# A change to a kernel

A Trainium2 kernel in Tile for eight cores. Each change is traced through the code before it is run; then its result is given, and at the end why.

## The inputs

From the reference program:

~~~python
kernel_name = 'mk_recurrent_d1_jaxref_r2_92911a'
~~~

The reference program's inputs, by name, type and shape, before any split over the cores:

~~~text
L0_attn_x: bfloat16 [4, 1024, 1024]
L0_attn_Wq: bfloat16 [1024, 1024]
L0_attn_Wk: bfloat16 [256, 1024]
L0_attn_Wv: bfloat16 [256, 1024]
L0_attn_Wo: bfloat16 [1024, 1024]
L0_ffn_in_gamma: bfloat16 [1024]
L0_ffn_in_beta: bfloat16 [1024]
L0_ffn_agg_w: bfloat16 [1024, 1024]
L0_ffn_agg_b: bfloat16 [1024]
L0_ffn_pn_gamma: bfloat16 [1024]
L0_ffn_pn_beta: bfloat16 [1024]
L0_ffn_d1_w: bfloat16 [1024, 4096]
L0_ffn_d1_b: bfloat16 [4096]
L0_ffn_d2_w: bfloat16 [4096, 1024]
L0_ffn_d2_b: bfloat16 [1024]
L0_ffn_bc_w: bfloat16 [1024, 1024]
L0_ffn_bc_b: bfloat16 [1024]
L0_ffn_gate_w: bfloat16 [1024, 1024]
L0_ffn_gate_b: bfloat16 [1024]
L0_ffn_out_gamma: bfloat16 [1024]
L0_ffn_out_beta: bfloat16 [1024]
~~~

## The kernel

This version passes the check below.

~~~python
import numpy as np
import concourse.bass as bass
import concourse.tile as tile
from concourse import mybir
from concourse.masks import make_identity
from concourse.libnrt import (
    PhysicalAddress,
    get_dma_mask_from_physical,
    logical_to_physical_core_id,
)
F32 = mybir.dt.float32
BF16 = mybir.dt.bfloat16
AF = mybir.ActivationFunctionType
OP = mybir.AluOpType
AX = mybir.AxisListType
ENG = mybir.EngineType
ALL8 = ("core_a", "core_b", "hbm")
GROUPS = [list(range(8))]
def input_shard_spec():
    return {
        "L0_attn_x": (("core_a", "core_b"), None, None),
        "L0_attn_Wq": ("hbm", None),
        "L0_attn_Wk": ("hbm", None),
        "L0_attn_Wv": ("hbm", None),
        "L0_attn_Wo": ("hbm", None),
        "L0_ffn_agg_w": (None, "hbm"),
        "L0_ffn_agg_b": ("hbm",),
        "L0_ffn_d1_w": (None, ALL8),
        "L0_ffn_d1_b": (ALL8,),
        "L0_ffn_d2_w": (ALL8, None),
        "L0_ffn_bc_w": (None, "hbm"),
        "L0_ffn_bc_b": ("hbm",),
        "L0_ffn_gate_w": (None, "hbm"),
        "L0_ffn_gate_b": ("hbm",),
        "L0_ffn_out_gamma": ("hbm",),
        "L0_ffn_out_beta": ("hbm",),
    }
def route(arm, rank):
    lg = arm.logical
    dst = logical_to_physical_core_id(lg - lg % 8 + rank, arm.node_id_4, trn_type="TRN2")
    pa = PhysicalAddress.from_phys(dst)
    return pa, get_dma_mask_from_physical(arm.pa.phys, dst)
def bits(mask):
    return bin(mask).count("1")
def pick(mask, n):
    out, got = 0, 0
    for e in range(16):
        if mask >> e & 1 and got < n:
            out |= 1 << e
            got += 1
    return out
def kernel(tc, ins, outs):
    nc = tc.nc
    out = outs[0]
    i = {k.replace("L0_attn_", "").replace("L0_ffn_", ""): v for k, v in ins.items()}
    i = {k: v[:] for k, v in i.items()}
    x = i["x"]
    x = x.rearrange("b t c -> (b t) c")
    V, S, G, T, SP = nc.vector, nc.scalar, nc.gpsimd, nc.tensor, nc.sync
    eye = nc.inline_tensor(
        np.repeat(np.repeat(np.eye(4, dtype=np.float32), 2, axis=0)[:, None, :], 128, axis=1), name="eye4"
    )
    gat = nc.dram_tensor("gat", [4, 1024, 1024], BF16)
    from contextlib import ExitStack
    with ExitStack() as es:
        pool = lambda name, bufs=1: es.enter_context(tc.sbuf_pool(name=name, bufs=bufs))
        const, work = pool("const"), pool("work", 2)
        pp = es.enter_context(tc.psum_pool(name="ps", bufs=1))
        NC = 4
        r_agg = const.tile([4, 8, 128], BF16, name="r_agg")
        r_d2 = [const.tile([32, 8, 128], BF16, name=f"r_d2_{k}") for k in range(4)]
        yo = [const.tile([128, 4, 256], BF16, name=f"yo{c}") for c in range(NC)]
        r_st = [const.tile([128, 2, 2], F32, name=f"r_st{c}") for c in range(NC)]
        cc = es.enter_context(
            tc.collective(
                replica_groups=GROUPS,
                shared_outs=[r_agg[:]] + [r[:] for r in r_d2] + [t[:] for t in yo] + [t[:] for t in r_st] + [gat[:]],
                sems=5 + 2 * NC + 8,
            )
        )
        s_agg, s_d2, s_st = cc.sems[0], cc.sems[1:5], cc.sems[5 : 5 + NC]
        s_y, s_out = cc.sems[5 + NC : 5 + 2 * NC], cc.sems[5 + 2 * NC : 13 + 2 * NC]
        pid = SP.partition_id()
        h = pid & 1
        xt = const.tile([128, 8, 1024], BF16, name="xt", tag="xt")
        xv = x.rearrange("(t p) c -> p t c", p=128)
        wq_n = const.tile([128, 4, 1024], BF16, name="wq_n", tag="natA")
        wk_n = const.tile([128, 1024], BF16, name="wk_n")
        wv_n = const.tile([128, 1024], BF16, name="wv_n")
        wo_n = const.tile([128, 4, 2, 512], BF16, name="wo_n")
        gw = const.tile([128, 8, 512], BF16, name="gw")
        aw = const.tile([128, 8, 512], BF16, name="aw", tag="natB")
        d1 = const.tile([128, 8, 512], BF16, name="d1")
        d2 = const.tile([128, 4, 1024], BF16, name="d2")
        bw = const.tile([128, 8, 512], BF16, name="bw")
        xh = const.tile([128, 8, 512], BF16, name="xh")
        kp = lambda w: w.rearrange("(k p) o -> p k o", p=128)
        gam = const.tile([128, 512], BF16, name="gam")
        bet = const.tile([128, 512], BF16, name="bet")
        rowv = lambda a: a.rearrange("(o f) -> o f", o=1)
        held = []
        def ld(o, in_):
            d = SP.dma_start(out=o, in_=in_)
            if held:
                tc.add_manual_dep(d.ins, held[0].ins.name, mybir.DependencyInfo(mybir.DependencyClass.Sync, mybir.DependencyReason.DATA), reason="keep the DMA queues short for the send")
            return d
        def load(o, in_, n):
            step = 8 // n
            for k in range(0, 8, step):
                ld(o[:, k : k + step], in_[:, k : k + step])
        def ld_x(t):
            ld(xt[:, t, :], xv[:, t, :])
        xr8 = const.tile([8, 128], BF16, name="xr8")
        ld(xr8[:], x[1023, :].rearrange("(k p) -> k p", p=128))
        load(aw[:], kp(i["agg_w"]), 4)
        ld_x(0)
        ld_x(1)
        ld(wk_n[:], i["Wk"])
        ld_x(2)
        ld_x(3)
        ld(wv_n[:], i["Wv"])
        wqv = i["Wq"].rearrange("(o p) c -> p o c", p=128)
        for o in range(4):
            ld(wq_n[:, o, :], wqv[:, o, :])
        def loads2():
            load(d1[:], kp(i["d1_w"]), 4)
            for o in range(4):
                ld(d2[:, o, :], kp(i["d2_w"])[:, o, :])
            for t in range(4, 8):
                ld_x(t)
        def loads3():
            load(gw[:], kp(i["gate_w"]), 4)
            load(bw[:], kp(i["bc_w"]), 4)
            ld(gb[:], rowv(i["gate_b"]))
            ld(bcb[:], rowv(i["bc_b"]))
            for t in range(0, 8, 2):
                ld(xh[:, t : t + 2, :], xv[:, t : t + 2, bass.ds(h * 512, 512)])
            ld(gam[:], rowv(i["out_gamma"]).broadcast_to([128, 512]))
            ld(bet[:], rowv(i["out_beta"]).broadcast_to([128, 512]))
            wov = i["Wo"].rearrange("(o p) c -> p o c", p=128)
            for o in range(0, 4, 2):
                ld(wo_n[:, o : o + 2, 0, :], wov[:, o : o + 2, bass.ds(h * 512, 512)])
                ld(wo_n[:, o : o + 2, 1, :], wov[:, o : o + 2, bass.ds(512 - h * 512, 512)])
        sel = const.tile([128, 4], F32, name="sel")
        SP.dma_start(out=sel[:], in_=eye[bass.ds(pid, 1), :, :].rearrange("o p f -> (o p) f"))
        prm = const.tile([48, 128], BF16, name="prm")
        row = 0
        at = {}
        for nm in ["in_gamma", "in_beta", "agg_b", "pn_gamma", "pn_beta", "d1_b", "d2_b"]:
            n = i[nm].shape[0] // 128
            S.dma_start(out=prm[row : row + n, :], in_=i[nm].rearrange("(k p) -> k p", p=128))
            at[nm] = (row, n)
            row += n
        gb = const.tile([1, 512], BF16, name="gb")
        bcb = const.tile([1, 512], BF16, name="bcb")
        rowv = lambda a: a.rearrange("(o f) -> o f", o=1)
        nh = const.tile([128, 8], F32, name="nh")
        V.memset(nh[:], -0.5)
        ident = const.tile([128, 128], BF16, name="ident")
        make_identity(nc, ident[:])
        inv_n = const.tile([128, 128], F32, name="inv_n")
        V.memset(inv_n[:], 1.0 / 1024)
        ones_b = const.tile([1, 128], BF16, name="ones_b")
        V.memset(ones_b[:], 1.0)
        m_band0 = const.tile([128, 128], BF16, name="m_band0")
        V.memset(m_band0[:], 1.0)
        G.affine_select(out=m_band0[:], in_=m_band0[:], pattern=[[-1, 128]], compare_op=OP.is_gt, fill=0.0, base=0, channel_multiplier=1)
        G.memset(m_band0[0:4, :], 1.0)
        def ps_s(shape, dt, name):
            return pp.tile(shape, dt, tag="S", bufs=2, name=name)
        def ps_acc(shape, dt, name):
            return pp.tile(shape, dt, tag="acc", bufs=2, name=name)
        def ps_mm(shape, dt, name):
            return pp.tile(shape, dt, tag="mm", bufs=1, name=name)
        alt = {"on": True, "k": 0}
        def ps_b(shape, dt, name):
            alt["k"] ^= 1
            return ps_acc(shape, dt, name) if alt["on"] and alt["k"] else ps_mm(shape, dt, name)
        def ps_ch(shape, dt, name):
            return pp.tile(shape, dt, tag="ch", bufs=1, name=name)
        prmT = const.tile([128, 48], F32, name="prmT")
        def params():
            ptp = ps_s([128, 48], BF16, "ptp")
            T.transpose(ptp[:], prm[:, :], ident[0:48, 0:48])
            V.tensor_copy(out=prmT[:], in_=ptp[:])
        P = lambda nm: prmT[:, at[nm][0] : at[nm][0] + at[nm][1]]
        perblk = lambda a, n: a.rearrange("p (k o) -> p k o", o=1).broadcast_to([128, a.shape[1], n])
        xnT = const.tile([128, 8, 1024], BF16, name="xnT")
        mr = const.tile([128, 8, 2], F32, name="mr")
        flip = [0]
        first_ops = []
        def evac(o, in_):
            flip[0] ^= 1
            if flip[0]:
                V.tensor_copy(out=o, in_=in_)
            else:
                S.copy(out=o, in_=in_)
        def ln_tile(t):
            st = work.tile([128, 2, 6], F32, name="st")
            for k in range(2):
                bn = V.bn_stats(out=st[:, k, :], in_=xt[:, t, k * 512 : k * 512 + 512])
                tc.add_manual_dep(bn.ins, first_ops[0].ins.name, mybir.DependencyInfo(mybir.DependencyClass.NoSync, mybir.DependencyReason.DATA), reason="the chain's start goes first")
            V.bn_aggr(out=mr[:, t, :], in_=st[:])
            V.tensor_scalar(out=mr[:, t, 1:2], in0=mr[:, t, 1:2], scalar1=1e-5, scalar2=None, op0=OP.add)
            G.tensor_tensor(out=mr[:, t, 1:2], in0=mr[:, t, 1:2], in1=nh[:, 0:1], op=OP.pow)
            xn_t = work.tile([128, 1024], BF16, name="xn_t")
            V.tensor_scalar(out=xn_t[:], in0=xt[:, t, :], scalar1=mr[:, t, 0:1], scalar2=mr[:, t, 1:2], op0=OP.subtract, op1=OP.mult)
            ps = ps_s([128, 8, 128], BF16, "tps")
            for k in range(8):
                T.transpose(ps[:, k, :], xn_t[:, k * 128 : k * 128 + 128], ident[:])
            S.copy(out=xnT[:, :, t * 128 : t * 128 + 128], in_=ps[:])
        def w_tr(src, dst):
            ps = ps_s([128, 8, 128], BF16, "tps")
            for k in range(8):
                T.transpose(ps[:, k, :], src(k), ident[:])
            evac(dst, ps[:])
        wkT = const.tile([128, 8, 128], BF16, name="wkT")
        wvT = const.tile([128, 8, 128], BF16, name="wvT")
        wqT = const.tile([128, 8, 4, 2, 64], BF16, name="wqT")
        woT = const.tile([128, 2, 4, 512], BF16, name="woT")
        th2 = const.tile([128, 2, 8, 4], F32, name="th2")
        th = th2[:, 0]
        def chain_ln(t2, n, dst, eps, twice=False):
            V.tensor_tensor(out=t2[:, 1], in0=t2[:, 0], in1=t2[:, 0], op=OP.mult)
            ps = ps_ch([128, 16 * n], F32, "cps")
            T.matmul(ps[:], lhsT=inv_n[:], rhs=t2.rearrange("p a k b -> p (a k b)"), start=True, stop=True)
            sm = work.tile([128, 2, n], F32, name=f"sm_{n}")
            V.tensor_reduce(out=sm[:], in_=ps[:].rearrange("p (a k b) -> p a b k", a=2, k=8), axis=AX.X, op=OP.add)
            m2 = work.tile([128, n], F32, name=f"m2_{n}")
            V.tensor_tensor(out=m2[:], in0=sm[:, 0], in1=sm[:, 0], op=OP.mult)
            if twice:
                V.tensor_tensor(out=m2[:], in0=sm[:, 1], in1=m2[:], op=OP.subtract)
                V.tensor_scalar(out=m2[:], in0=m2[:], scalar1=1.0 + eps[1], scalar2=eps[0] * eps[1], op0=OP.mult, op1=OP.add)
            else:
                V.scalar_tensor_tensor(out=m2[:], in0=sm[:, 1], scalar=eps, in1=m2[:], op0=OP.add, op1=OP.subtract)
            G.tensor_tensor(out=m2[:], in0=m2[:], in1=nh[:, 0:n], op=OP.pow)
            V.tensor_tensor(out=dst, in0=t2[:, 0], in1=sm[:, 0].rearrange("p (o b) -> p o b", o=1).broadcast_to([128, 8, n]), op=OP.subtract)
            return m2
        chain = []
        def stage(gap, cost):
            return lambda f: chain.append((gap, cost, f))
        def stats_mm(t2, n):
            V.tensor_tensor(out=t2[:, 1], in0=t2[:, 0], in1=t2[:, 0], op=OP.mult)
            ps = ps_ch([128, 16 * n], F32, "cps")
            T.matmul(ps[:], lhsT=inv_n[:], rhs=t2.rearrange("p a k b -> p (a k b)"), start=True, stop=True)
            sm = work.tile([128, 2, n], F32, name=f"sm_{n}")
            V.tensor_reduce(out=sm[:], in_=ps[:].rearrange("p (a k b) -> p a b k", a=2, k=8), axis=AX.X, op=OP.add)
            m2 = work.tile([128, n], F32, name=f"m2_{n}")
            V.tensor_tensor(out=m2[:], in0=sm[:, 0], in1=sm[:, 0], op=OP.mult)
            return sm, m2
        bcol = lambda a, k: a.rearrange("p (o b) -> p o b", o=1).broadcast_to([128, k, a.shape[1]])
        xl2 = const.tile([128, 2, 8, 1], F32, name="xl2")
        xz = const.tile([128, 8, 1], F32, name="xz")
        xln = const.tile([128, 8, 1], BF16, name="xln")
        identf = const.tile([128, 128], F32, name="identf")
        G.tensor_copy(out=identf[:], in_=ident[:])
        @stage(0.0, 0.1)
        def _():
            xps = ps_ch([128, 8], BF16, "xps")
            T.transpose(xps[:], xr8[:], ident[0:8, 0:8])
            V.tensor_copy(out=xl2[:, 0, :, 0], in_=xps[:])
        @stage(0.6, 0.2)
        def _():
            sm, m2 = stats_mm(xl2[:], 1)
            V.tensor_tensor(out=m2[:], in0=sm[:, 1], in1=m2[:], op=OP.subtract)
            V.tensor_scalar(out=m2[:], in0=m2[:], scalar1=1.0 + 1e-6, scalar2=1e-11, op0=OP.mult, op1=OP.add)
            G.tensor_tensor(out=m2[:], in0=m2[:], in1=nh[:, 0:1], op=OP.pow)
            V.tensor_tensor(out=xz[:], in0=xl2[:, 0], in1=bcol(sm[:, 0], 8), op=OP.subtract)
            params()
            V.scalar_tensor_tensor(out=xz[:], in0=xz[:], scalar=m2[:, 0:1], in1=perblk(P("in_gamma"), 1), op0=OP.mult, op1=OP.mult)
            first_ops.append(V.tensor_tensor(out=xln[:], in0=xz[:], in1=perblk(P("in_beta"), 1), op=OP.add))
        asb = const.tile([128, 4], F32, name="asb")
        @stage(1.6, 0.8)
        def _():
            aps = ps_ch([128, 4], F32, "aps")
            for m in range(4):
                for k in range(8):
                    T.matmul(aps[:, m : m + 1], lhsT=aw[:, k, m * 128 : m * 128 + 128], rhs=xln[:, k, :], start=k == 0, stop=k == 7)
            V.tensor_tensor(out=asb[:], in0=aps[:], in1=P("agg_b"), op=OP.add)
        atb = const.tile([4, 128], BF16, name="atb")
        @stage(0.4, 0.3)
        def _():
            ats = ps_ch([4, 128], F32, "ats")
            T.transpose(ats[:], asb[:], identf[:])
            V.tensor_copy(out=atb[:], in_=ats[:])
            inc = cc.remote_dma_broadcast_einops(r_agg[:], atb[:], remote_sem=s_agg, repeat="R p f -> S p R f")
            held[:] = [cc.last_trigger]
            loads2()
            held[:] = []
            cc.wait_inc(s_agg, inc, acquire=[r_agg[:]])
        pnb = const.tile([128, 8], BF16, name="pnb")
        d1b = const.tile([128, 4], F32, name="d1b")
        @stage(4.5, 0.3)
        def _():
            tps = ps_ch([128, 8, 4], F32, "thp")
            for r in range(8):
                T.matmul(tps[:, r, :], lhsT=r_agg[:, r, :], rhs=ident[0:4, 0:4], start=True, stop=True)
            V.tensor_copy(
                out=th.rearrange("p (h m) b -> p h m b", h=2),
                in_=tps[:].rearrange("p (b h) m -> p h m b", h=2),
            )
        def chain_step(step):
            tz = work.tile([128, 8, 4], F32, name="tzc")
            tT = work.tile([128, 8, 4], BF16, name="tT")
            rstd = []
            @stage(1.2, 0.25)
            def _():
                sm, m2 = stats_mm(th2[:], 4)
                V.tensor_tensor(out=tz[:], in0=th, in1=bcol(sm[:, 0], 8), op=OP.subtract)
                V.tensor_tensor(out=tT[:], in0=tz[:], in1=perblk(P("pn_gamma"), 4), op=OP.mult)
                V.scalar_tensor_tensor(out=m2[:], in0=sm[:, 1], scalar=1e-6, in1=m2[:], op0=OP.add, op1=OP.subtract)
                G.tensor_tensor(out=m2[:], in0=m2[:], in1=nh[:, 0:4], op=OP.pow)
                V.tensor_tensor(out=th, in0=th, in1=perblk(P("d2_b"), 4), op=OP.add)
                rstd.append(m2)
            if step == 0:
                @stage(0.3, 0.8)
                def _():
                    V.tensor_copy(out=pnb[:], in_=P("pn_beta"))
                    fps = ps_s([128, 4], F32, "fps")
                    for m in range(4):
                        for k in range(8):
                            T.matmul(fps[:, m : m + 1], lhsT=d1[:, k, m * 128 : m * 128 + 128], rhs=pnb[:, k : k + 1], start=k == 0, stop=k == 7)
                    V.tensor_tensor(out=d1b[:], in0=fps[:], in1=P("d1_b"), op=OP.add)
            hg = work.tile([128, 4, 4], BF16, name="hg")
            @stage(1.6, 0.8)
            def _():
                hps = ps_ch([128, 4, 4], F32, "hps")
                for m in range(4):
                    for k in range(8):
                        T.matmul(hps[:, m, :], lhsT=d1[:, k, m * 128 : m * 128 + 128], rhs=tT[:, k, :], start=k == 0, stop=k == 7)
                hs = work.tile([128, 4, 4], F32, name="hs")
                V.tensor_tensor(out=hs[:], in0=hps[:], in1=bcol(rstd[0][:], 4), op=OP.mult)
                V.tensor_tensor(out=hs[:], in0=hs[:], in1=perblk(d1b[:], 4), op=OP.add)
                S.activation(out=hg[:], in_=hs[:], func=AF.Gelu)
            ob = work.tile([32, 128], BF16, name="ob")
            o32 = work.tile([128, 32], BF16, name="o32")
            @stage(2.5, 0.8)
            def _():
                ops = ps_ch([128, 8, 4], F32, "ops")
                for n in range(8):
                    for m in range(4):
                        T.matmul(ops[:, n, :], lhsT=d2[:, m, n * 128 : n * 128 + 128], rhs=hg[:, m, :], start=m == 0, stop=m == 3)
                V.tensor_copy(out=o32[:], in_=ops[:].rearrange("p n b -> p (n b)"))
            @stage(0.5, 0.1)
            def _():
                tp2 = ps_ch([32, 128], BF16, "tp2")
                T.transpose(tp2[:], o32[:], ident[:])
                V.tensor_copy(out=ob[:], in_=tp2[:])
                inc = cc.remote_dma_broadcast_einops(r_d2[step][:], ob[:], remote_sem=s_d2[step], repeat="R p f -> S p R f")
                if step == 0:
                    held[:] = [cc.last_trigger]
                    loads3()
                    held[:] = []
                cc.wait_inc(s_d2[step], inc, acquire=[r_d2[step][:]])
            @stage(4.3, 0.3)
            def _():
                rps = ps_ch([128, 8, 4], F32, "rps")
                for r in range(8):
                    T.matmul(rps[:].rearrange("p n b -> p (n b)"), lhsT=r_d2[step][:, r, :], rhs=ident[0:32, 0:32], start=r == 0, stop=r == 7)
                V.tensor_tensor(out=th, in0=rps[:], in1=th, op=OP.add)
        for step in range(4):
            chain_step(step)
        BCh = const.tile([128, 512], BF16, name="BCh")
        @stage(1.3, 2.4)
        def _():
            tsel = const.tile([128, 8, 4], F32, name="tsel")
            V.tensor_tensor(out=tsel[:], in0=th, in1=sel[:].rearrange("p (o b) -> p o b", o=1).broadcast_to([128, 8, 4]), op=OP.mult)
            town = const.tile([128, 8], F32, name="town")
            V.tensor_reduce(out=town[:], in_=tsel[:], axis=AX.X, op=OP.add)
            trep = const.tile([128, 8, 128], BF16, name="trep")
            V.tensor_copy(out=trep[:], in_=perblk(town[:], 128))
            bps = ps_ch([128, 512], F32, "bps")
            for k in range(8):
                T.matmul(bps[:], lhsT=trep[:, k, :], rhs=bw[:, k, :], start=k == 0, stop=False)
            T.matmul(bps[:], lhsT=ones_b[:], rhs=bcb[:], start=False, stop=True)
            V.tensor_scalar(out=BCh[:], in0=bps[:], scalar1=0.5, scalar2=None, op0=OP.mult)
            clock["bc"] = True
        kT = const.tile([128, 1024], BF16, name="kT")
        qT = const.tile([128, 4, 1024], BF16, name="qT")
        va = const.tile([128, 8, 2, 65], BF16, name="va")
        G.memset(va[:], 1.0)
        vs = const.tile([128, 2, 65], BF16, name="vs")
        G.memset(vs[:], 0.0)
        def parts(alloc, mms, done, cost):
            st = {}
            def unit(j):
                if j == 0:
                    st["ps"] = alloc()
                for f in mms[j : j + 3]:
                    f(st["ps"])
                if j + 3 >= len(mms):
                    done(st["ps"])
            return [(cost * min(3, len(mms) - j), lambda j=j: unit(j)) for j in range(0, len(mms), 3)]
        def proj_k(c):
            return parts(
                lambda: ps_b([128, 512], F32, "kps"),
                [lambda ps, k=k: T.matmul(ps[:], lhsT=wkT[:, k, :], rhs=xnT[:, k, c * 512 : c * 512 + 512], start=k == 0, stop=k == 7) for k in range(8)],
                lambda ps: S.copy(out=kT[:, c * 512 : c * 512 + 512], in_=ps[:]), 0.27)
        def proj_v(c):
            def mm(ps, t):
                for k in range(8):
                    T.matmul(ps[:, t], lhsT=xnT[:, k, (c * 4 + t) * 128 : (c * 4 + t) * 128 + 128], rhs=wvT[:, k, :], start=k == 0, stop=k == 7)
            def done(ps):
                S.copy(out=va[:, c * 4 : c * 4 + 4, :, 0:64], in_=ps[:])
                if c == 0:
                    G.tensor_copy(out=vs[0:4], in_=va[0:4, 0])
            return parts(lambda: ps_b([128, 4, 2, 64], F32, "vps"), [lambda ps, t=t: mm(ps, t) for t in range(4)], done, 0.5)
        def proj_q(c, o):
            return parts(
                lambda: ps_b([128, 512], F32, "qps"),
                [lambda ps, k=k: T.matmul(ps[:], lhsT=wqT[:, k, o, :, :].rearrange("p a d -> p (a d)"), rhs=xnT[:, k, c * 512 : c * 512 + 512], start=k == 0, stop=k == 7) for k in range(8)],
                lambda ps: evac(qT[:, o, c * 512 : c * 512 + 512], ps[:]), 0.27)
        def wq_tr(ob):
            ps = ps_s([128, 8, 128], BF16, "tps")
            for k in range(8):
                T.transpose(ps[:, k, :], wq_n[:, ob, k * 128 : k * 128 + 128], ident[:])
            o0, half = (2 * ob) % 4, ob // 2
            evac(wqT[:, :, o0 : o0 + 2, half, :], ps[:].rearrange("p k (a d) -> p k a d", a=2))
        yn = [const.tile([128, 2, 4, 128], BF16, name=f"yn{c}") for c in range(NC)]
        yT = [const.tile([128, 4, 256], BF16, name=f"yT{c}") for c in range(NC)]
        rl = const.tile([128, NC, 4, 4], F32, name="rl")
        def segments(c):
            t0 = 2 * c
            seg = []
            for kb in range(max(0, t0 - 4), t0 + 2):
                qs = [t for t in (t0, t0 + 1) if kb <= t <= kb + 4]
                seg.append((kb, qs[0], len(qs), False))
            qs = [t for t in (t0, t0 + 1) if t >= 5]
            if qs:
                seg.append((0, qs[0], len(qs), True))
            seg.sort(key=lambda s: -s[2])
            groups = []
            for s in seg:
                for g in groups:
                    if sum(x[2] for x in g) + s[2] <= 4:
                        g.append(s)
                        break
                else:
                    groups.append([s])
            return groups
        def attention(c, o):
            groups = segments(c)
            left = [sum(1 for g in groups for s in g if s[1] <= t < s[1] + s[2]) for t in (2 * c, 2 * c + 1)]
            st = {"begun": False}
            units = []
            def scores(grp):
                n = sum(s[2] for s in grp) * 128
                sc = ps_s([128, 2, 512], F32, "sc")
                pos = 0
                for kb, t0, nt, sink in grp:
                    for e in range(2):
                        T.matmul(sc[:, e, pos : pos + nt * 128], lhsT=kT[e * 64 : e * 64 + 64, kb * 128 : kb * 128 + 128], rhs=qT[e * 64 : e * 64 + 64, o, t0 * 128 : (t0 + nt) * 128], start=True, stop=True)
                    pos += nt * 128
                pt = work.tile([128, 2, 512], BF16, name="pt", bufs=4)
                S.activation(out=pt[:, :, 0:n], in_=sc[:, :, 0:n], func=AF.Exp, scale=0.125)
                pos = 0
                for kb, t0, nt, sink in grp:
                    for t in range(t0, t0 + nt):
                        blk = pt[:, :, pos : pos + 128]
                        if sink:
                            pass
                        elif t == kb:
                            G.affine_select(out=blk, in_=blk, pattern=[[0, 2], [1, 128]], compare_op=OP.is_ge, fill=0.0, base=0, channel_multiplier=-1)
                        elif t == kb + 4 and kb == 0:
                            G.tensor_tensor(out=blk, in0=blk, in1=m_band0[:].rearrange("p (o f) -> p o f", o=1).broadcast_to([128, 2, 128]), op=OP.mult)
                        elif t == kb + 4:
                            G.affine_select(out=blk, in_=blk, pattern=[[0, 2], [-1, 128]], compare_op=OP.is_gt, fill=0.0, base=0, channel_multiplier=1)
                        pos += 128
                st[id(grp)] = pt
            def values(grp, last):
                if not st["begun"]:
                    st["acc"] = ps_acc([128, 2, 2, 65], F32, "acc")
                acc, pt = st["acc"], st[id(grp)]
                pos = 0
                for kb, t0, nt, sink in grp:
                    for t in range(t0, t0 + nt):
                        tt = t - 2 * c
                        left[tt] -= 1
                        for e in range(2):
                            rhs = vs[:, e, :] if sink else va[:, kb, e, :]
                            T.matmul(acc[:, tt, e, :], lhsT=pt[:, e, pos : pos + 128], rhs=rhs, start=not st["begun"], stop=left[tt] == 0, skip_group_check=True)
                            st["begun"] = True
                        pos += 128
                if last:
                    r = rl[:, c, o, :].rearrange("p (t e) -> p t e", t=2)
                    V.reciprocal(out=r, in_=acc[:, :, :, 64])
                    V.tensor_tensor(
                        out=yn[c][:, :, o, :].rearrange("p t (e d) -> p t e d", e=2),
                        in0=acc[:, :, :, 0:64],
                        in1=r.rearrange("p t (e x) -> p t e x", x=1).broadcast_to([128, 2, 2, 64]), op=OP.mult)
            for gi, grp in enumerate(groups):
                n = sum(s[2] for s in grp)
                units.append((0.2 + n * 0.08, lambda grp=grp: scores(grp), 0.1 + n * 0.11, lambda grp=grp, last=gi == len(groups) - 1: values(grp, last)))
            return units
        sl_s = const.tile([128, 6, 128], F32, name="sl_s")
        sl_p = const.tile([128, 6, 128], BF16, name="sl_p")
        sl_t = const.tile([128, 6, 128], BF16, name="sl_t")
        sl_m = const.tile([128, 2], F32, name="sl_m")
        def safe_rows(c, o, t, e):
            kbs = list(range(max(0, t - 4), t + 1)) + ([0] if t >= 5 else [])
            n = len(kbs)
            hd = slice(e * 64, e * 64 + 64)
            ps = ps_s([128, 2, 512], F32, "slps")
            for j, kb in enumerate(kbs):
                T.matmul(ps[:, j // 4, (j % 4) * 128 : (j % 4) * 128 + 128], lhsT=qT[hd, o, t * 128 : t * 128 + 128], rhs=kT[hd, kb * 128 : kb * 128 + 128], start=True, stop=True)
            V.tensor_copy(out=sl_s[:, 0 : min(n, 4), :].rearrange("p j f -> p (j f)"), in_=ps[:, 0, 0 : min(n, 4) * 128])
            if n > 4:
                V.tensor_copy(out=sl_s[:, 4:n, :].rearrange("p j f -> p (j f)"), in_=ps[:, 1, 0 : (n - 4) * 128])
            low = -3.0e38
            for j, kb in enumerate(kbs):
                if kb == t:
                    G.affine_select(out=sl_s[:, j, :], in_=sl_s[:, j, :], pattern=[[-1, 128]], compare_op=OP.is_ge, fill=low, base=0, channel_multiplier=1)
                elif j == 5:
                    G.memset(sl_s[:, j, 4:128], low)
                elif kb == t - 4:
                    f0 = 4 if kb == 0 else 0
                    G.affine_select(out=sl_s[:, j, f0:128], in_=sl_s[:, j, f0:128], pattern=[[1, 128 - f0]], compare_op=OP.is_gt, fill=low, base=f0, channel_multiplier=-1)
            V.tensor_reduce(out=sl_m[:, 0:1], in_=sl_s[:, 0:n, :].rearrange("p j f -> p (j f)"), axis=AX.X, op=OP.max)
            V.tensor_scalar(out=sl_m[:, 0:1], in0=sl_m[:, 0:1], scalar1=-0.125, scalar2=None, op0=OP.mult)
            S.activation(out=sl_p[:, 0:n, :], in_=sl_s[:, 0:n, :], func=AF.Exp, scale=0.125, bias=sl_m[:, 0:1])
            pt = ps_s([128, 6, 128], BF16, "slpt")
            for j in range(n):
                T.transpose(pt[:, j, :], sl_p[:, j, :], ident[:])
            V.tensor_copy(out=sl_t[:, 0:n, :], in_=pt[:, 0:n, :])
            acc = ps_acc([128, 65], F32, "slacc")
            for j, kb in enumerate(kbs):
                T.matmul(acc[:], lhsT=sl_t[:, j, :], rhs=va[:, kb, e, :], start=j == 0, stop=j == n - 1)
            V.reciprocal(out=sl_m[:, 1:2], in_=acc[:, 64:65])
            V.tensor_scalar(out=yn[c][:, t - 2 * c, o, hd], in0=acc[:, 0:64], scalar1=sl_m[:, 1:2], scalar2=None, op0=OP.mult)
        okt = const.tile([128, 2, 64], F32, name="okt")
        okm = const.tile([128, 4], F32, name="okm")
        unsafe = const.tile([1, 4], mybir.dt.int32, name="unsafe")
        flags = {}
        def check_rows(c0, c1):
            n = (c1 - c0) * 16
            r = rl[:, c0:c1].rearrange("p c o k -> p (c o k)")
            V.tensor_scalar(out=okt[:, 0, 0:n], in0=r, scalar1=1e20, scalar2=None, op0=OP.is_le)
            V.scalar_tensor_tensor(out=okt[:, 1, 0:n], in0=r, scalar=1e-30, in1=okt[:, 0, 0:n], op0=OP.is_ge, op1=OP.mult)
            V.tensor_reduce(out=okm[:, c0 : c0 + 1], in_=okt[:, 1, 0:n], axis=AX.X, op=OP.min)
            ps = ps_ch([1, 1], F32, "okps")
            T.matmul(ps[:], lhsT=okm[:, c0 : c0 + 1], rhs=inv_n[:, 0:1], start=True, stop=True)
            V.tensor_scalar(out=unsafe[:, c0 : c0 + 1], in0=ps[:], scalar1=0.1249, scalar2=None, op0=OP.is_lt)
        def guard(c0, c1):
            bad = nc.values_load(unsafe[0:1, c0 : c0 + 1], engines=[ENG.PE, ENG.Activation, ENG.DVE, ENG.Pool], min_val=0, max_val=1)
            with tc.If(bad > 0):
                for c in range(c0, c1):
                    for t in (2 * c, 2 * c + 1):
                        for o in range(4):
                            for e in range(2):
                                safe_rows(c, o, t, e)
        def y_exchange(c):
            ps = ps_s([128, 4, 2, 128], BF16, "yps")
            for o in range(4):
                for t in range(2):
                    T.transpose(ps[:, o, t, :], yn[c][:, t, o, :], ident[:])
            V.tensor_copy(out=yT[c][:], in_=ps[:].rearrange("p o t q -> p o (t q)"))
            for arm in tc.SwitchCoreId([ENG.Pool]):
                pa, mask = route(arm, (arm.logical % 8) ^ 1)
                cc.remote_dma(yo[c][:], yT[c][:], remote_sem=s_y[c], pid=pa.pnc, routing_id=pa.rid, dma_engine_mask=mask)
            cc.wait_inc(s_y[c], 16, acquire=[yo[c][:]])
        uq = const.tile([128, 2, 8, 512], BF16, name="uq", tag="xt")
        u, xq = uq[:, 0], uq[:, 1]
        st2 = const.tile([128, 8, 2], F32, name="st2")
        sg = u
        def gate(t):
            def done(ps):
                S.activation(out=sg[:, t, :], in_=ps[:], func=AF.Tanh, scale=0.5)
                V.tensor_scalar(out=sg[:, t, :], in0=sg[:, t, :], scalar1=1.0, scalar2=None, op0=OP.add)
                V.tensor_scalar(out=xq[:, t, :], in0=xh[:, t, :], scalar1=mr[:, t, 0:1], scalar2=mr[:, t, 1:2], op0=OP.subtract, op1=OP.mult)
                clock["gates"] += 1
            mms = [lambda ps: T.matmul(ps[:], lhsT=ones_b[:], rhs=gb[:], start=True, stop=False)]
            mms += [lambda ps, k=k: T.matmul(ps[:], lhsT=xnT[:, k, t * 128 : t * 128 + 128], rhs=gw[:, k, :], start=False, stop=k == 7) for k in range(8)]
            return parts(lambda: ps_b([128, 512], F32, "gps"), mms, done, 0.27)
        pair = lambda a: a.rearrange("p (o f) -> p o f", o=1).broadcast_to([128, 2, 512])
        def gate_u(t):
            ut = u[:, t : t + 2, :]
            V.tensor_tensor(out=ut, in0=ut, in1=pair(BCh[:]), op=OP.mult)
            for tt in (t, t + 1):
                G.tensor_tensor(out=u[:, tt, :], in0=u[:, tt, :], in1=xq[:, tt, :], op=OP.add)
            for tt in (t, t + 1):
                st = work.tile([128, 6], F32, name="st6")
                V.bn_stats(out=st[:], in_=u[:, tt, :])
                V.bn_aggr(out=st2[:, tt, :], in_=st[:])
        def stats(c):
            s2 = slice(2 * c, 2 * c + 2)
            for arm in tc.SwitchCoreId([ENG.Pool]):
                pa, mask = route(arm, (arm.logical % 8) ^ 1)
                cc.remote_dma(r_st[c][:], st2[:, s2, :], remote_sem=s_st[c], pid=pa.pnc, routing_id=pa.rid, dma_engine_mask=mask)
            cc.wait_inc(s_st[c], 16, acquire=[r_st[c][:]], expected_ns=5000)
            own, oth = st2[:, s2, :], r_st[c]
            V.tensor_tensor(out=mu[:, s2], in0=own[:, :, 0], in1=oth[:, :, 0], op=OP.add)
            V.tensor_scalar(out=mu[:, s2], in0=mu[:, s2], scalar1=0.5, scalar2=None, op0=OP.mult)
            V.tensor_tensor(out=df[:, s2], in0=own[:, :, 0], in1=oth[:, :, 0], op=OP.subtract)
            V.tensor_tensor(out=df[:, s2], in0=df[:, s2], in1=df[:, s2], op=OP.mult)
            V.tensor_tensor(out=rs[:, s2], in0=own[:, :, 1], in1=oth[:, :, 1], op=OP.add)
            V.tensor_scalar(out=rs[:, s2], in0=rs[:, s2], scalar1=0.5, scalar2=1e-6, op0=OP.mult, op1=OP.add)
            V.scalar_tensor_tensor(out=rs[:, s2], in0=df[:, s2], scalar=0.25, in1=rs[:, s2], op0=OP.mult, op1=OP.add)
            G.tensor_tensor(out=rs[:, s2], in0=rs[:, s2], in1=nh[:, 0:2], op=OP.pow)
            V.scalar_tensor_tensor(out=mu[:, s2], in0=mu[:, s2], scalar=-1.0, in1=rs[:, s2], op0=OP.mult, op1=OP.mult)
        mu = const.tile([128, 8], F32, name="mu")
        rs = const.tile([128, 8], F32, name="rs")
        df = const.tile([128, 8], F32, name="df")
        def g_tile(t):
            for tt in (t, t + 1):
                S.activation(out=u[:, tt, :], in_=u[:, tt, :], func=AF.Identity, scale=rs[:, tt : tt + 1], bias=mu[:, tt : tt + 1])
            ut = u[:, t : t + 2, :]
            V.tensor_tensor(out=ut, in0=ut, in1=pair(gam[:]), op=OP.mult)
            V.tensor_tensor(out=ut, in0=ut, in1=pair(bet[:]), op=OP.add)
            tz = work.tile([128, 2, 512], BF16, name="tz", bufs=1)
            S.activation(out=tz[:], in_=ut, func=AF.Tanh)
            V.scalar_tensor_tensor(out=ut, in0=tz[:], scalar=1.0, in1=ut, op0=OP.add, op1=OP.mult)
        osb = const.tile([128, 8, 512], BF16, name="outsb", tag="natB")
        wo_p = const.tile([128, 4, 2, 4, 2, 64], BF16, name="wo_p", tag="natA")
        def wo_tr(ob, s):
            G.tensor_copy(out=wo_p[:, ob, s], in_=wo_n[:, ob, s, :].rearrange("p (a o d) -> p o a d", a=2, d=64))
            ps = ps_b([128, 4, 128], BF16, "wops")
            for o in range(4):
                T.transpose(ps[:, o, :], wo_p[:, ob, s, o, :, :].rearrange("p a d -> p (a d)"), ident[:])
            S.copy(out=woT[:, s, :, ob * 128 : ob * 128 + 128], in_=ps[:])
        def out_proj(t):
            c, tt = t // 2, t % 2
            def done(ps):
                V.tensor_tensor(out=u[:, t, :], in0=ps[:], in1=u[:, t, :], op=OP.mult)
                (V if t >= 6 else G).tensor_tensor(out=osb[:, t, :], in0=u[:, t, :], in1=xh[:, t, :], op=OP.add)
                send_out(t)
            def alloc():
                if tt == 0:
                    g_tile(t)
                return ps_b([128, 512], F32, "sps")
            mms = [
                lambda ps, s=s, o=o: T.matmul(ps[:], lhsT=(yT if s == 0 else yo)[c][:, o, tt * 128 : tt * 128 + 128], rhs=woT[:, s, o, :], start=s == 0 and o == 0, stop=s == 1 and o == 3)
                for s in range(2) for o in range(4)
            ]
            return parts(alloc, mms, done, 0.27)
        def send_out(t):
            rows = slice(t * 128, t * 128 + 128)
            src = osb[:, t, :]
            dst = lambda ap, b, h: ap[b, rows, h * 512 : h * 512 + 512]
            for arm in tc.SwitchCoreId([ENG.Pool, ENG.SP]):
                r = arm.logical % 8
                if r:
                    pa, mask = route(arm, 0)
                    cc.remote_dma(dst(gat, r // 2, r % 2), src, remote_sem=s_out[t], pid=pa.pnc, routing_id=pa.rid, dma_engine_mask=pick(mask, 8))
                else:
                    SP.dma_start(out=dst(out, 0, 0), in_=src)
                    cc.wait_inc(s_out[t], 56, acquire=[gat[:, rows, :]])
                    SP.dma_start(out=dst(out, 0, 1), in_=dst(gat, 0, 1))
                    SP.dma_start(out=out[1:4, rows, :], in_=gat[1:4, rows, :])
        def att(c):
            for o in range(4):
                attention(c, o)
            y_exchange(c)
        COST = {}
        clock = {"t": 0.0, "chain": 0.0, "bc": False, "n": 0, "gates": 0, "u": 0}
        def step_chain(most=99):
            while chain and most and clock["chain"] + chain[0][0] <= clock["t"] + 0.35:
                most -= 1
                gap, cost, f = chain.pop(0)
                f()
                clock["t"] += cost
                clock["chain"] = clock["t"]
        def run(cost, f, *a):
            step_chain()
            if clock["bc"] and 2 * clock["u"] + 2 <= clock["gates"]:
                gate_u(2 * clock["u"])
                stats(clock["u"])
                clock["u"] += 1
            f(*a)
            clock["t"] += COST.get(clock["n"], cost)
            clock["n"] += 1
        def halve():
            V.tensor_scalar(out=gam[:], in0=gam[:], scalar1=0.5, scalar2=None, op0=OP.mult)
            V.tensor_scalar(out=bet[:], in0=bet[:], scalar1=0.5, scalar2=None, op0=OP.mult)
        def mix(att, work_):
            seq, late = [], []
            for cs, fs, cv, fv in att:
                seq.append((cs, fs))
                late.append((cv, fv))
                if len(late) > 2:
                    seq.append(late.pop(0))
            seq += late
            total, work_total = sum(q[0] for q in seq), sum(w[0] for ws in work_ for w in ws)
            done = spent = 0.0
            for ws in work_:
                for j, w in enumerate(ws):
                    run(*w)
                    spent += w[0]
                    ahead = 0.2 if j == len(ws) - 1 else -0.3
                    while seq and done < total * spent / work_total + ahead:
                        q = seq.pop(0)
                        run(*q)
                        done += q[0]
            for q in seq:
                run(*q)
        A = lambda c: [u_ for o in range(4) for u_ in attention(c, o)] + []
        wtr = lambda w_n, dst: (0.9, w_tr, lambda k: w_n[:, k * 128 : k * 128 + 128], dst[:])
        def runs(units):
            for w in units:
                run(*w)
        flat = lambda ls: [w for l in ls for w in l]
        with tc.manual_schedule(engines={ENG.PE}):
            for _ in range(4):
                clock["t"] = clock["chain"] + chain[0][0]
                step_chain(1)
            run(1.0, ln_tile, 0)
            run(1.0, ln_tile, 1)
            run(*wtr(wk_n, wkT))
            run(1.0, ln_tile, 2)
            run(1.0, ln_tile, 3)
            run(*wtr(wv_n, wvT))
            runs(proj_k(0))
            runs(proj_v(0))
            for ob in range(4):
                run(0.7, wq_tr, ob)
            for o in range(4):
                runs(proj_q(0, o))
            alt["on"] = False
            first = [[(0.7, ln_tile, t)] for t in range(4, 8)] + [proj_k(1), proj_v(1)]
            q1 = [proj_q(1, o) for o in range(4)]
            gates = [gate(t) for t in range(8)]
            wt = [[(0.4, wo_tr, ob, s_)] for ob in range(4) for s_ in range(2)]
            first += gates[0:4] + [w for o in range(4) for w in (gates[4 + o], wt[o])]
            outs_ = [out_proj(t) for t in range(8)]
            run(0.0, halve)
            mix(A(0) + A(1), first)
            run(0.1, check_rows, 0, 2)
            runs(q1[0])
            run(0.3, guard, 0, 2)
            run(0.6, y_exchange, 0)
            run(0.6, y_exchange, 1)
            mix(A(2), q1[1:] + wt[4:] + outs_[0:2])
            while chain:
                clock["t"] = max(clock["t"], clock["chain"] + chain[0][0])
                step_chain()
            for _ in range(NC):
                run(0.0, lambda: None)
            mix(A(3), outs_[2:3])
            run(0.1, check_rows, 2, 4)
            alt["on"] = True
            runs(flat(outs_[3:4]))
            run(0.3, guard, 2, 4)
            run(0.6, y_exchange, 2)
            run(0.6, y_exchange, 3)
            runs(flat(outs_[4:8]))
~~~

## The check

Each version is built for the chip and then run in the instruction-level simulator with its race detector on. The run must end, and the outputs must be finite and agree with the reference within bounds. A version can fail by a data race, a semaphore race, a deadlock, NaN or inf, wrong values, a read of memory that it has not written, or a refusal by the build. The simulator fills memory that was never written with NaN and refuses most reads of bytes that still belong to an earlier tile. Tile gives a tile its slot at its first write; tiles of one tag take their slots in the order in which the code first writes them, while other ready work may be reordered; a deadlock over slots is found when the kernel is built. The race detector takes semaphore waits and drains, with what follows from them, as order. Queue order serves between TensorE's matmuls and transposes, except in the row-tile case below; on another engine it does not order a compute instruction's write after an earlier compute instruction's read, whatever the distance. It also counts as data races, when nothing orders them, two engines on one PSUM bank and 32-partition quadrant, reads included; two matmuls from different row tiles of one tiling mode into one bank and quadrant; and two Pool instructions in which different Q7 cores both read or both write the same 16 partitions, the cores being counted from each operand's start partition. A wait on an engine's compute instruction covers its earlier compute instructions. Most reads of SBUF or PSUM bytes last written under another tensor's name are refused, padding included.

## Change 1, to the kernel above

~~~diff
--- before.py
+++ after.py
@@ -537,6 +537,7 @@
             V.tensor_scalar(out=okt[:, 0, 0:n], in0=r, scalar1=1e20, scalar2=None, op0=OP.is_le)
             V.scalar_tensor_tensor(out=okt[:, 1, 0:n], in0=r, scalar=1e-30, in1=okt[:, 0, 0:n], op0=OP.is_ge, op1=OP.mult)
             V.tensor_reduce(out=okm[:, c0 : c0 + 1], in_=okt[:, 1, 0:n], axis=AX.X, op=OP.min)
+        def check_all(c0):
             ps = ps_ch([1, 1], F32, "okps")
             T.matmul(ps[:], lhsT=okm[:, c0 : c0 + 1], rhs=inv_n[:, 0:1], start=True, stop=True)
             V.tensor_scalar(out=unsafe[:, c0 : c0 + 1], in0=ps[:], scalar1=0.1249, scalar2=None, op0=OP.is_lt)
@@ -722,23 +723,24 @@
             first += gates[0:4] + [w for o in range(4) for w in (gates[4 + o], wt[o])]
             outs_ = [out_proj(t) for t in range(8)]
             run(0.0, halve)
+            one = lambda c, f, *a: [(c, f) + a]
             mix(A(0) + A(1), first)
-            run(0.1, check_rows, 0, 2)
+            run(0.0, check_rows, 0, 2)
             runs(q1[0])
-            run(0.3, guard, 0, 2)
-            run(0.6, y_exchange, 0)
-            run(0.6, y_exchange, 1)
-            mix(A(2), q1[1:] + wt[4:] + outs_[0:2])
+            mix(A(2), [q1[1], one(0.1, check_all, 0), q1[2], one(0.5, guard, 0, 2), one(0.6, y_exchange, 0), q1[3], one(0.6, y_exchange, 1)] + wt[4:] + outs_[0:2])
+            run(0.0, check_rows, 2, 3)
             while chain:
                 clock["t"] = max(clock["t"], clock["chain"] + chain[0][0])
                 step_chain()
             for _ in range(NC):
                 run(0.0, lambda: None)
-            mix(A(3), outs_[2:3])
-            run(0.1, check_rows, 2, 4)
+            mix(A(3), [outs_[2][:2], one(0.1, check_all, 2), outs_[2][2:], one(0.5, guard, 2, 3), one(0.6, y_exchange, 2), outs_[3]])
+            run(0.0, check_rows, 3, 4)
             alt["on"] = True
-            runs(flat(outs_[3:4]))
-            run(0.3, guard, 2, 4)
-            run(0.6, y_exchange, 2)
+            runs(outs_[4])
+            run(0.1, check_all, 3)
+            runs(outs_[5][:2])
+            run(0.5, guard, 3, 4)
             run(0.6, y_exchange, 3)
-            runs(flat(outs_[4:8]))
+            runs(outs_[5][2:])
+            runs(flat(outs_[6:8]))
~~~

### Trace

1. The diff, hunk by hunk.
- `check_rows` now stops after the `okm[:, c0:c0+1]` reduce. New `check_all(c0)` holds the `okps` matmul (tag "ch") and the write of `unsafe[:, c0:c0+1]`.
- `one` wraps one call as a work list.
- After the first mix: `check_rows(0, 2)`, then `q1[0]`. `check_all(0)`, `guard(0, 2)`, `y_exchange(0)` and `y_exchange(1)` move inside the mix of A(2).
- `check_rows(2, 3)` follows that mix. `check_all(2)`, `guard(2, 3)`, `y_exchange(2)` and `outs_[3]` go into the mix of A(3).
- Column 3 gets its own check and guard. `outs_[4]` precedes them, and `outs_[5]` is split around `guard(3, 4)` and `y_exchange(3)`.

2. Flag columns. Does each read have a writer? `check_rows(0,2)`, `(2,3)` and `(3,4)` write `okm` columns 0, 2 and 3. `check_all(0)`, `(2)` and `(3)` read the same columns and write `unsafe` columns 0, 2 and 3. The guards load columns 0, 2 and 3. For n = 32, 16, 16, the reads of `okt[:, :, 0:n]` match what was just written. A good column sums 128 × 1/1024 = 0.125, which is not below 0.1249. Rows of `rl` for c = 2 are complete because `mix` ends with `for q in seq: run(*q)` before `check_rows(2, 3)`; the same holds for c = 3.

3. Does A(2) read `qT` before `q1` writes it, now that the pacing changes? In `segments(2)` the lengths sum to 11, in groups of 4, 4 and 3. Score costs are 0.52, 0.52, 0.44 and value costs 0.54, 0.54, 0.43, so 2.99 per o and 11.96 in all. The old work total was 6.48 + 1.6 + 4.32 = 12.40; the new one is 14.20.
- The sequence starts s0a s0b s0c v0a s1a. So s1a comes when done = 2.02, s2a when done = 5.01, s3a when done = 8.00.
- Inside `q1[1]`, after two units, spent = 1.62 and the target is 1.36 − 0.3 = 1.06, below 2.02. At its end the target is 1.82 + 0.2 = 2.02, already after the last write of o = 1.
- Before the end of `q1[2]`, spent = 3.88 and the target is 2.97, below 5.01.
- Before the end of `q1[3]`, spent = 7.14 and the target is 5.71, below 8.00.
Each `qT[:, o, 512:1024]` is therefore written in code before its first scores. o = 0 is covered by `runs(q1[0])`.

4. PSUM space and slots. "S" is 2 × 4 KiB, which is four banks; "acc" has two, "mm" one, "ch" one: eight banks, unchanged. What is open when a guard runs inside a mix? Values of one o finish before those of the next begin, since `late` is popped in order, so at most one attention `acc` is open. `safe_rows` takes "acc" for `slacc`, 32 times for `guard(0, 2)`. One slot is held by the open accumulator; each `slacc` takes the other and is freed by the `V.reciprocal` and `V.tensor_scalar` that read it inside the same block. Neither needs anything after the block, so no cycle appears as long as slots come from a free pool. `sc` is consumed by its Exp within `scores`, so "S" has no holder awaiting later PE work. `pt` tiles in waiting use the work pool, which `safe_rows` does not touch.

5. Does the open accumulation suffer from `slacc` with `start=True`? The Trainium skill (PSUM page) says such a matmul clears written-bits over its own 2 KiB bank and quadrants only. `slacc` lies in another bank than the open tile, so the partial sums survive.

6. The "mm" tag with `alt["on"] = False`. `outs_[2][:2]` leaves its tile open over `check_all(2)`. `check_all` uses "ch", and the attention units use "S" and "acc". Nothing asks for "mm" until `outs_[2][2:]` ends it. `guard(2, 3)` comes after that.

7. `outs_[5]` has 8 matmuls in units of 3, 3, 2. After `[:2]` its tile is open, in "acc" or "mm" by the toggle, across `guard(3, 4)` and `y_exchange(3)`. Attention is over, so at most one "acc" slot is held and `slacc` has the other. `y_exchange` uses "S". `[2:]` then adds matmuls 6 and 7 and evacuates.

8. Exchange before projection. `out_proj(0)` and `(1)` read `yT[0]`, `yo[0]`: `y_exchange(0)` precedes `outs_[0:2]` in the list. `outs_[2]` and `outs_[3]` need c = 1, done in the second mix. `outs_[4]` and both parts of `outs_[5]` need c = 2, exchanged in the third mix. `outs_[6:8]` follow `y_exchange(3)`. Each exchange comes after the guard for its c, so a rewritten `yn[c]` is what gets transposed. The semaphores `s_y[c]` are still raised once each to 16.

9. Does `g_tile(0)` still find `rs` and `mu` written? `stats(0)` is emitted by `run` once the chain sets `clock["bc"]`. Work ahead of `outs_[0]` in the second mix rises from 8.08 of 12.40 to 9.88 of 14.20. In total the clock there gains about 0.2 in moved costs, plus a larger share of A(2), so the chain is, if anything, further along than before. `g_tile(2)` and `g_tile(4)` follow the forced chain and the four empty runs.

10. `safe_rows` inputs. `guard(0, 2)` reads `qT` columns below 512, written by `proj_q(0, o)`; `guard(2, 3)` reads t = 4, 5, written by all of `q1`. `kT` and `va` are complete after the first mix. PE order around `guard` is the code order, with `check_all` before it. The shared scratch `okt` is reused under Tile's tracked dependencies, which also produce the waits.

11. Weighing. No read precedes its writer, no bank is shared, and semaphore counts are unchanged. The riskiest new access is `slacc` taking an "acc" slot while an attention or `outs_[5]` tile is open across the `If`; `def ps_acc` with `bufs=2` and the evacuation inside `safe_rows` close it. How the builder orders slots around an `If` block is not printed, which leaves some doubt towards a deadlock. The forecast is that the version passes.

Verdict before the run: it passes the check (chance of passing: 77 in 100).

### Result

The version deadlocked.

~~~text
concourse.bass_interp.DeadlockException: Deadlock detected!
Tile slacc_7893 (needed by I-7868, BassTileConditionalBlock from kernel.py::546) is waiting for a slot of tag 'acc' of pool 'ps' (bufs=2); only 1 of that tag's slots is held (by acc_7838), but this control-flow block can't start until as many are free as its body uses.
If the tiles on a line above must be live at the same time, raise bufs= for their tag or give some of them another tag.
Core 0, ins I-8413, InstMatmult from kernel.py::481 deadlocked waiting for instruction I-7868, BassTileConditionalBlock from kernel.py::546 to start in instruction I-8413
Core 0, ins I-8414, InstMatmult from kernel.py::481 deadlocked waiting for instruction I-8413, InstMatmult from kernel.py::481 to start in instruction I-8414
Core 0, ins I-8415, InstMatmult from kernel.py::481 deadlocked waiting for instruction I-8413, InstMatmult from kernel.py::481 to start in instruction I-8415
Core 0, ins I-8417, InstMatmult from kernel.py::481 deadlocked waiting for instruction I-8415, InstMatmult from /op
~~~

## Trying a fix

The message says that the If block of `guard` needs a slot of 'acc' for `slacc`, that `acc_7838` holds one of the two, and that the block starts only when as many are free as its body uses. `safe_rows` runs 32 times in `guard(0, 2)` and takes `slacc` from "acc" each time, so the body uses both slots. The change put the guard inside the mix of A(2), where an accumulator of `values` can be open. Its next matmul follows the block in the fixed PE order, so neither can proceed; the last line is cut. The guard in the mix of A(3), and the one between the parts of `outs_[5]`, carry the same risk. The body can use a tag that nothing holds across a guard. "ch" is one: every "ch" tile is read out inside its own stage or `check_all`. No ninth bank exists for a third "acc" slot.

~~~diff
--- before.py
+++ after.py
@@ -523,5 +523,5 @@
                 T.transpose(pt[:, j, :], sl_p[:, j, :], ident[:])
             V.tensor_copy(out=sl_t[:, 0:n, :], in_=pt[:, 0:n, :])
-            acc = ps_acc([128, 65], F32, "slacc")
+            acc = ps_ch([128, 65], F32, "slacc")
             for j, kb in enumerate(kbs):
                 T.matmul(acc[:], lhsT=sl_t[:, j, :], rhs=va[:, kb, e, :], start=j == 0, stop=j == n - 1)
~~~

With `slacc` in "ch", the blocks no longer ask for an "acc" slot. They need one "ch" slot, freed by the earlier `okps` or chain evacuation, and both "S" slots, whose tiles need no later PE work. The eight banks stay as they are. The new risk is a chain stage or a waiting remote count tied to "ch", but PE code order already fixes that order. A second fault hidden by the build failure remains possible in the paced mixes. Chance of passing: 84 in 100.

The patched version passed the check.

The run confirms that `slacc` in "ch" removes the deadlock and that no second fault was hidden; it was not run on a chip. The patch cures the fault and keeps every moved call, but one slot now serves all `slacc` tiles of a guard. "where an accumulator of `values` can be open" does not hold at `guard(0, 2)`, nor does "carry the same risk" for the one between the parts of `outs_[5]`: neither meets a held "acc" slot.

## Why change 1 failed

The deciding rule comes from the message: an `If` block starts only when each tag has as many free slots as its whole body uses for tiles first written in it. The try has this right but puts it in the mix of A(2).

The cost arithmetic likely puts it at `guard(2, 3)`; the message does not name the call. A(3) totals 4 × 3.18 = 12.72 and the work 5.52. Before that guard 2.26 is spent, so the target is 5.21 + 0.2 = 5.41. The first value group of o = 1 is emitted at done 4.74 and ends at 5.28, so its `acc` is open, and its other value matmuls come after the guard.

Before the change each guard ran after its `mix` had emptied `for q in seq: run(*q)`, so no attention accumulator was open.

On a chip. The build stops while the instructions are being ordered, so no program exists and nothing reaches a chip.

The trace in hindsight. Step 4 reached the place and went wrong: "each `slacc` takes the other and is freed", so "no cycle appears as long as slots come from a free pool". It assumed that the body's tiles take slots one at a time inside the block. The printed text has `tc.If(bad > 0)` around many `ps_acc` tiles on a two-slot tag, with an accumulator open across it in fixed PE order. That was the warning; the exact reservation rule appears only in the message.

The step also did not compute which guard meets an open accumulator. At `guard(0, 2)` the target is 3.92 and done is 4.03, just after the last values of o = 0, so none is open there.

Step 7 left the toggle open, and its "`slacc` has the other" repeats the false assumption. 32 `ps_b` calls precede `outs_[4]`, so it takes "acc" and `outs_[5]` takes "mm"; `guard(3, 4)` had no holder in "acc". Step 11 named the right access, wrongly closed it with `bufs=2`, and then left the right doubt open without following it up. The patched version makes that doubt moot, since no "ch" tile stays open across a guard.

To carry over. When a Tile `If` stands between the first and last use of a tile, and the later uses must follow the block, as in a manual PE order, that tile's slot stays held. Count the slots per tag that the tiles first written in the whole body use: that many must come free before the block starts, without waiting for anything ordered after it, not one at a time inside it.
